# A change to a kernel

A Trainium2 kernel in raw Bass. Each change is traced through the code before it is run; then its result is given, and at the end why.

## The inputs

From the reference program:

~~~python
kernel_name = 'mk_hybrid_d1_jaxref_r8_fc5d6f'
~~~

The reference program's inputs, by name, type and shape:

~~~text
L0_attn_a_x: float32 [1, 2048, 128]
L0_attn_a_adaptive_scale: float32 [16]
L0_attn_a_Wq: float32 [1024, 128]
L0_attn_a_bq: float32 [1024]
L0_attn_a_Wk: float32 [1024, 128]
L0_attn_a_bk: float32 [1024]
L0_attn_a_Wv: float32 [1024, 128]
L0_attn_a_bv: float32 [1024]
L0_attn_a_Wo: float32 [128, 1024]
L0_attn_a_bo: float32 [128]
L0_attn_a_gamma: float32 [128]
L0_attn_a_beta: float32 [128]
L0_attn_b_w_aq: float32 [128, 8, 128]
L0_attn_b_w_ak: float32 [128, 8, 128]
L0_attn_b_w_av: float32 [128, 8, 128]
L0_attn_b_w_ao: float32 [8, 128, 128]
L0_ffn_W1: float32 [128, 512]
L0_ffn_b1: float32 [512]
L0_ffn_W2: float32 [512, 128]
L0_ffn_b2: float32 [128]
~~~

## The kernel

This version passes the check below. Parts that the changes do not touch are left out, as marked.

~~~python
from contextlib import ExitStack
import numpy as np
import concourse.bass as bass
from concourse import mybir
F32 = mybir.dt.float32
F32R = mybir.dt.float32r
F16 = mybir.dt.float16
I32 = mybir.dt.int32
ALU = mybir.AluOpType
ACT = mybir.ActivationFunctionType
X_AXIS = mybir.AxisListType.X
P = 128
T = 2048
D = 128
TILES = T // P
BLK = 512
BLOCKS = T // BLK
BT = BLK // P
EPS = 1e-5
HA, DA = 16, 64
SCALE_A = DA ** -0.5
ITER_A = HA // 2
# ... lines 23 to 25 left out
SLOTS_A = 4
LAG_A = 3
PR_SLOTS = 3
HEAD_STEPS = (0, 4)
MOVES = 6
RINGS_A = 3
WV_AT = 2 * DA
WCOL = WV_AT + DA
# ... lines 34 to 36 left out
HB, DB = 8, 128
# ... lines 38 to 45 left out
SLOTS_B = 4
PR_SLOTS_B = 3
INTER = 512
CH = INTER // P
SETTLE = [("y", 0), ("y", 1), ("y", 2), ("x", 0), ("x", 1), ("y", 3), ("x", 2), ("x", 3)]
SLOTS_LN = 8
# ... lines 52 to 57 stand in the diff
def ring_items_a(ul, step, first, last):
    hs, qb = divmod(ul, BLOCKS)
    ahead, at = (1, 2 * step + 4) if step < 6 else (2, 2 * step - 12)
# ... lines 61 to 69 left out
    if not (last and hs == 1) and qb < 3 and step in HEAD_STEPS:
        part = HEAD_STEPS.index(step)
# ... lines 72 to 84 left out
    for qb, steps in enumerate(PLAN_B):
        for step, words in enumerate(steps):
# ... lines 87 to 104 left out
    hs, qb = divmod(ul, BLOCKS)
    items = []
    for item in ITEMS_OF_PLAN_B[qb, step]:
# ... lines 108 to 110 left out
        if item[0] in ("turned", "output") and first and ul == 0:
# ... lines 112 to 117 left out
    hs, qb = divmod(ul, BLOCKS)
# ... lines 119 to 121 left out
RING_A = count_items(ring_items_a, UNITS_A, lambda ul: STEPS_A)
RING_A_LAST = count_items(ring_items_a, UNITS_A, lambda ul: STEPS_A, last=True)
LEAD_A = BLOCKS + 2 + 16 + 1 + 4
ROWS_LEAD = BLOCKS + 16
# ... lines 126 to 131 left out
SKIP = 2
END_A = LEAD_A - SKIP + 1 + (ITER_A - 1) * RING_A + RING_A_LAST + 2
# ... lines 134 to 152 left out
    for g, (it, ul, step) in enumerate(PLACES_B):
        items_at[g] = []
        for item in ring_items_b(ul, step, it == 0, it == ITER_B - 1):
# ... lines 156 to 172 left out
    it, ul, step = PLACES_B[g - delay]
    return [(it * 2 + ul // BLOCKS, n, item[1]) for n, item in ITEMS_B[g - delay] if item[0] == "project"]
def build(nc, x, adaptive_scale, Wq, bq, Wk, bk, Wv, bv, Wo, bo, gamma, beta,
          w_aq, w_ak, w_av, w_ao, W1, b1, W2, b2, rope_cos, rope_sin, out):
    ctx = ExitStack()
    with ctx:
        def sb(name, shape, dt=F32):
            return ctx.enter_context(nc.sbuf_tensor(name, shape, dt))
        def pb(name, shape):
            return ctx.enter_context(nc.psum_tensor(name, shape, F32))
        def sem(name):
            return ctx.enter_context(nc.semaphore(name))
        X = sb("X", [P, TILES, D])
        XN = sb("XN", [P, TILES, D])
        XNT = sb("XNT", [P, T])
# ... lines 188 to 204 stand in the diff
        F = sb("F", [P, 2, BLK])
        HS = sb("HS", [P, BLOCKS, BLK], F16)
        LS = sb("LS", [P, BLOCKS, BLK], F16)
        score0 = sb("score0", [P, HA])
        biases = sb("biases", [P, HA])
        bias_squares = sb("bias_squares", [P, HA])
        qk_sums = sb("qk_sums", [P, HA])
        qk_parts = sb("qk_parts", [P, 2, HA])
        qk_bound = sb("qk_bound", [P, 2, HA])
        qk_exp = sb("qk_exp", [P, 2, HA])
        qk_up = sb("qk_up", [P, 2, HA])
        qk_down = sb("qk_down", [P, 2, HA])
# ... lines 217 to 225 stand in the diff
        rowmask = sb("rowmask", [BT, BT, P])
        bo_b = sb("bo_b", [P, D])
        gamma_b = sb("gamma_b", [P, D])
        beta_b = sb("beta_b", [P, D])
        b2_b = sb("b2_b", [P, D])
# ... lines 231 to 240 left out
        ones_f = sb("ones_f", [P, P])
# ... lines 242 to 258 left out
        sraw = F[:, 1, P:P + HA]
        WH, WL = (SHARED[:, i * HA * WCOL // 2:(i + 1) * HA * WCOL // 2].bitcast(F16).rearrange(
            "p (h c) -> p h c", c=WCOL) for i in range(2))
        QKB = SHARED[:, HA * WCOL:HA * WCOL + HA]
        wo_at = HA * WCOL + HA
        WoT = SHARED[:, wo_at:wo_at + 8 * D].rearrange("p (j c) -> p j c", c=D)
        A2 = SHARED[:, wo_at + 8 * D:wo_at + 8 * D + T].rearrange("p (t c) -> p t c", c=D)
# ... lines 266 to 274 stand in the diff
        VBS = PAB[:, :].bitcast(F16).rearrange("p (a t c) -> p a t c", a=2, c=VB)
        w_scaled = PAB[:, half_ab:2 * half_ab].rearrange("p (h c) -> p h c", c=P)
        bv_wide = PAB[:, 0:8 * P].rearrange("p (j c) -> p j c", c=P)
        PRA = [PR[:, 0, :], PR[:, 1, :], VF[:, :, :].rearrange("p a q -> p (a q)")]
        PRB = [PR[:, 0, 0:BLK], PR[:, 0, BLK:2 * BLK], PBUF[:, 4 * BLK:5 * BLK]]
        PAH = PBUF[:, 0:2 * BLK].bitcast(F16).rearrange("p (s q) -> p s q", s=SLOTS_B)
        PAL = PBUF[:, 2 * BLK:4 * BLK].bitcast(F16).rearrange("p (s q) -> p s q", s=SLOTS_B)
# ... lines 282 to 290 left out
        RING = [pb(f"RING{i}", [P, BLK]) for i in range(2)]
        OO = pb("OO", [P, 2 * BLK])
        O = [OO[:, 0:BLK], OO[:, BLK:2 * BLK]]
        RING3 = [RING[0], RING[1], O[1]]
        QUARTER = [ST[i // 2][:, (i % 2) * BLK:(i % 2 + 1) * BLK] for i in range(4)]
        SB = [QUARTER[0], QUARTER[1]]
        OB = [(O[0], QUARTER[2]), (O[1], QUARTER[2])]
        TURN_B = [O[0], QUARTER[0], QUARTER[1], O[0]]
        RING3B = [RING[0], RING[1], QUARTER[3]]
# ... lines 300 to 303 left out
        fw_in = sem("fw_in")
        consts = sem("consts")
# ... lines 306 to 311 stand in the diff
        p_low_ready_b = sem("p_low_ready_b")
        vb_high = sem("vb_high")
# ... lines 314 to 327 left out
        wt_put = sem("wt_put")
# ... lines 329 to 335 left out
        wt_act = sem("wt_act")
# ... lines 337 to 352 left out
        bweights = sem("bweights")
# ... lines 354 to 360 left out
        def phase(n):
            s = Phase()
            s.ring_put = sem(f"ring_put_{n}")
            s.ring_taken = sem(f"ring_taken_{n}")
# ... lines 365 to 374 left out
        sa, sbb = phase("a"), phase("b")
# ... lines 376 to 378 left out
        def move_queries(eng, hs, blk):
            q = slice(blk * BLK, (blk + 1) * BLK)
            high, low = HS[:, blk, :], LS[:, blk, :]
            for dst, src in ((QL16[hs][0:DA, q], high[0:DA, :]), (QL16[hs][DA:P, q], low[0:DA, :]),
                             (QH16[hs][DA:P, q], high[0:DA, :])):
                eng.dma_start(dst, src).then_inc(parts_moved[blk], 16)
        def move_keys(eng, hs, blk, moved):
            q = slice(blk * BLK, (blk + 1) * BLK)
            high, low = HS[:, blk, :], LS[:, blk, :]
            for dst, src in ((KH16[hs][0:DA, q], high[DA:P, :]), (KH16[hs][DA:P, q], high[DA:P, :]),
                             (KL16[hs][DA:P, q], low[DA:P, :])):
                eng.dma_start(dst, src).then_inc(moved[blk], 16)
        block = ctx.enter_context(nc.Block())
        @block.sync
        def _(sp):
            xin = x[0].rearrange("(t p) c -> p t c", p=P)
            for b in range(BLOCKS):
                sp.dma_start(X[:, b * BT:(b + 1) * BT, :], xin[:, b * BT:(b + 1) * BT, :]).then_inc(x_in[b], 16)
            sp.dma_start(wqk_raw[0:DA, :, :], Wq.rearrange("(h d) c -> d h c", d=DA)).then_inc(w_in, 16)
            sp.dma_start(wqk_raw[DA:P, :, :], Wk.rearrange("(h d) c -> d h c", d=DA)).then_inc(w_in, 16)
            sp.dma_start(braw[:, 0:DA], bq.rearrange("(h d) -> h d", d=DA)).then_inc(w_in, 16)
            sp.dma_start(braw[:, DA:P], bk.rearrange("(h d) -> h d", d=DA)).then_inc(w_in, 16)
            sp.dma_start(sraw, adaptive_scale.partition_broadcast(P)).then_inc(w_in, 16)
            sp.dma_start(wv_raw, Wv.rearrange("(j p) c -> p j c", p=P)).then_inc(vw_in, 16)
            sp.dma_start(wo_raw, Wo.rearrange("p (j c) -> p j c", c=P)).then_inc(vw_in, 16)
            sp.dma_start(bv_col[:, :], bv.rearrange("(j p) -> p j", p=P), allow_slow_non_contiguous=True
                         ).then_inc(vw_in, 16)
            for dst, src in ((bo_b, bo), (gamma_b, gamma), (beta_b, beta), (b2_b, b2)):
                sp.dma_start(dst[:, :], src.partition_broadcast(P)).then_inc(c_in, 16)
            sp.dma_start(b1c[:, :], b1.rearrange("(j p) -> p j", p=P), allow_slow_non_contiguous=True
                         ).then_inc(fw_in, 16)
            sp.dma_start(W1s[:, :], W1).then_inc(fw_in, 16)
            sp.dma_start(W2s[:, :, :], W2.rearrange("(j p) n -> p j n", p=P)).then_inc(fw_in, 16)
            wait(sp, wt_put, 8)
# ... lines 413 to 418 stand in the diff
                sp.wait_ge(sa.ring_taken, blk + 1)
                move_keys(sp, 0, blk, keys_lead)
            for blk in range(1, BLOCKS):
                move_queries(sp, 0, blk)
            for g in range(ITER_A * G_A):
                head = g // STEPS_A // BLOCKS
                for n, item in ITEMS_A[g]:
                    if item[0] == "project":
                        sp.wait_ge(sa.ring_taken, n + 1)
                        wait(sp, sa.scores, head * BLOCKS * STEPS_A)
                        move_keys(sp, (head + 1) % 2, item[1], parts_moved)
                        move_queries(sp, (head + 1) % 2, item[1])
# ... lines 431 to 437 stand in the diff
                sp.dma_start(oout[:, b * BT:(b + 1) * BT, :], X[:, b * BT:(b + 1) * BT, :]).then_inc(out_done, 16)
            wait(sp, out_done, 16 * BLOCKS)
        @block.gpsimd
        def _(pool):
            tick = [0]
            def link(ins):
                tick[0] += 1
                ins.then_inc(pchain, 1)
                pool.wait_ge(pchain, tick[0])
# ... lines 447 to 465 left out
            for i in range(4):
                pool.wait_ge(wh_ready, i + 1)
                pool.tensor_tensor(WL[:, i * 4:i * 4 + 4, 0:P], w_scaled[:, i * 4:i * 4 + 4, :],
                                   WH[:, i * 4:i * 4 + 4, 0:P], ALU.subtract).then_inc(wl_ready, 1)
# ... lines 470 to 472 left out
            pool.tensor_tensor(bv_wide, bv_col[:, :].unsqueeze(2).broadcast_to((P, 8, P)),
                               vup[:, 0:1].unsqueeze(2).broadcast_to((P, 8, P)), ALU.mult).then_inc(bv_ready, 1)
# ... lines 475 to 482 left out
            pool.tensor_tensor(XN[:, :, :], XN[:, :, :], bo_b[:, :].unsqueeze(1).broadcast_to((P, TILES, D)),
                               ALU.add).then_inc(xbo, 1)
            pool.tensor_tensor(X[:, :, :], X[:, :, :], beta_b[:, :].unsqueeze(1).broadcast_to((P, TILES, D)),
                               ALU.add).then_inc(xbo, 1)
# ... lines 487 to 489 left out
            def scale_weights_b(head):
                pool.wait_ge(b_scaled, 1)
                pool.tensor_tensor(wb_tmp[:, head % 2, 0:2 * DB].rearrange("p (a c) -> p a c", c=DB),
                                   WQKB[:, head, :, :],
# ... lines 494 to 499 stand in the diff
                pool.tensor_tensor(WLB[:, head, :], wb_tmp[:, head % 2, :], WHB[:, head, :], ALU.subtract
                                   ).then_inc(wb_low, 1)
# ... lines 502 to 511 left out
            def add_b2(r, b):
                pool.wait_ge(xn_ready, (1 + 2 * r) * BLOCKS + b + 1)
                a = X[:, b * BT:(b + 1) * BT, :]
                pool.tensor_tensor(a, a, b2_b[:, :].unsqueeze(1).broadcast_to((P, BT, D)), ALU.add).then_inc(xb2, 1)
            half = DB // 2
            pool.wait_ge(wb_low, 1)
            for part, src in enumerate((WHB, WLB)):
                two = src[:, 0, 0:2 * DB].rearrange("p (a c) -> p a c", c=DB)
                pool.tensor_copy(swapped_b[:, part, :, 0:half], two[:, :, half:DB])
                pool.tensor_copy(swapped_b[:, part, :, half:DB], two[:, :, 0:half]).then_inc(swapped_ready, 1)
            for b in range(BLOCKS):
                add_b2(0, b)
            def rope_sum_b(j, item, f, swap):
                pool.wait_ge(sbb.ring_taken, item + 1)
                pool.tensor_tensor(f, f, swap, ALU.add).then_inc(sbb.rope_summed, 1)
            def low_b(hs, j, index, f):
                q = slice(j // 2 * BLK, (j // 2 + 1) * BLK)
                high, low = ((QH16, QL16), (KH16, KL16))[j % 2]
# ... lines 530 to 540 left out
            for g, (it, ul, step) in enumerate(PLACES_B):
# ... lines 542 to 544 left out
                pool.tensor_tensor(PAL[:, g % SLOTS_B, c0:BLK], PRB[g % PR_SLOTS_B][:, c0:BLK],
                                   PAH[:, g % SLOTS_B, c0:BLK], ALU.subtract).then_inc(p_low_ready_b, 1)
# ... lines 547 to 558 left out
        def _(act):
# ... lines 560 to 564 left out
            def transposed_block(n, bank):
                act.wait_ge(xnt_put, n + 1)
                b = n % BLOCKS
                act.activation(XNT[:, b * BLK:(b + 1) * BLK], bank, ACT.Copy).then_inc(xnt_ready, 1)
# ... lines 569 to 582 left out
            for half in range(2):
                act.activation(PAB[:, half * 8 * P:(half + 1) * 8 * P].rearrange("p (h c) -> p h c", c=P),
                               wqk_raw[:, half * 8:half * 8 + 8, :], ACT.Square, scale=16.0).then_inc(squared, 1)
# ... lines 586 to 588 left out
            def high_block(n, bank):
                act.wait_ge(xnt_put, n + 1)
                q = slice(n % BLOCKS * BLK, (n % BLOCKS + 1) * BLK)
                act.activation(XH[:, q], bank[:, :], ACT.Copy).then_inc(xh_ready, 1)
# ... lines 593 to 598 left out
            for b in range(2):
                high_block(2 + b, O[b])
                act.wait_ge(sa.ring_taken, b + 1)
                move_keys(act, 0, b, keys_lead)
            act.wait_ge(vscale_ready, 2)
            for i in range(2):
                act.wait_ge(wt_put, 4 + i + 1)
                act.activation(WH[:, i * 8:(i + 1) * 8, WV_AT:WCOL], QUARTER[i].rearrange("p (a c) -> p a c", c=DA),
                               ACT.Copy, scale=vup[:, 0:1]).then_inc(wv_high, 1)
            for i in range(2):
# ... lines 609 to 618 stand in the diff
                act.wait_ge(sa.scores, g + 1)
                head = u // BLOCKS
                scale = exp_scale[:, head:head + 1]
                act.activation(PRA[g % PR_SLOTS], ST[step % 2][:, :], ACT.Exp, scale=scale)
# ... lines 623 to 628 stand in the diff
                wait(act, ffn_put, r * BLOCKS + b - 1)
                act.activation(HID[b % 2][:, j, :], QUARTER[j], ACT.Relu, bias=b1c[:, j:j + 1]
                               ).then_inc(hid_ready, 1)
# ... lines 632 to 634 left out
            def high_weights_b(head):
                act.wait_ge(wb_put, head + 1)
                act.activation(WHB[:, head, :], wb_tmp[:, head % 2, :], ACT.Copy).then_inc(wb_high, 1)
# ... lines 638 to 672 left out
            def high_part_b(hs, j, index, scores_before, f):
# ... lines 674 to 676 left out
                high = (QH16, KH16)[j % 2]
                act.activation(high[hs][:, q], f, ACT.Copy).then_inc(sbb.high_ready, 1)
            def values_high_b(hs, part, bank, item):
                act.wait_ge(sbb.ring_put, item + 1)
                act.activation(VBS[:, hs, part * BT:(part + 1) * BT, V1B_AT:V2B_AT],
                               bank[:, :].rearrange("p (t c) -> p t c", c=DB), ACT.Copy).then_inc(vb_high, 1)
# ... lines 683 to 708 left out
            for g, (it, ul, step) in enumerate(PLACES_B):
# ... lines 710 to 712 left out
                scale = exp_scale_b[:, head:head + 1]
# ... lines 714 to 741 left out
        def _(dve):
            tick = [0]
            def link(ins):
                ins.then_inc(chain, 1)
                tick[0] += 1
                dve.wait_ge(chain, tick[0])
# ... lines 748 to 826 left out
            def power_of_two():
# ... lines 828 to 831 left out
                dve.tensor_scalar(vup[:, :].bitcast(I32), vexp[:, :].bitcast(I32), -1.0, float(204 << 23),
                                  ALU.mult, ALU.add).then_inc(vscale_ready, 1)
                dve.tensor_scalar(vdown[:, :].bitcast(I32), vexp[:, :].bitcast(I32), 1.0, float(50 << 23),
                                  ALU.mult, ALU.add).then_inc(vscale_ready, 1)
            def low_block(count, b, bank):
                dve.wait_ge(xh_ready, count)
                q = slice(b * BLK, (b + 1) * BLK)
                dve.tensor_tensor(XL[:, q], bank[:, :], XH[:, q], ALU.subtract).then_inc(xnt_ready, 1)
            scale_heads()
            for i in range(4):
                dve.wait_ge(wt_put, i + 1)
                dve.tensor_tensor(w_scaled[:, i * 4:i * 4 + 4, :].rearrange("p h (a c) -> p h a c", c=DA),
                                  QUARTER[i].rearrange("p (h a c) -> p h a c", a=2, c=DA),
                                  qk_table[:, i * 4:i * 4 + 4, :].unsqueeze(3).broadcast_to((P, 4, 2, DA)),
                                  ALU.mult).then_inc(wt_dve, 1)
            power_of_two()
            def take_projected_a(head, blk, bank, item):
                dve.wait_ge(sa.ring_put, item + 1)
# ... lines 850 to 854 left out
                dve.scalar_tensor_tensor(LS[:, blk, :], bank[:, :], bias, HS[:, blk, :],
                                         ALU.add, ALU.subtract).then_inc(sa.ring_taken, 1)
            def take_values_a(hs, half, bank, item):
                dve.wait_ge(sa.ring_put, item + 1)
# ... lines 859 to 861 left out
                dve.tensor_tensor(vp[:, :, V2_AT:VCOL], vf, vp[:, :, V1_AT:V2_AT], ALU.subtract
                                  ).then_inc(sa.ring_taken, 1)
            def take_max(s, bank, item, qt, c, width, chunks, last, unit):
                dve.wait_ge(s.ring_put, item + 1)
                dve.reduce_max(maxes[:, qt, c:c + 1], bank[:, 0:width], X_AXIS).then_inc(s.ring_taken, 1)
                if last:
                    dve.wait_ge(s.ring_taken, item + 1)
# ... lines 869 to 871 left out
            def take_max_a(bank, item, i, unit):
                dve.wait_ge(sa.ring_put, item + 1)
                dve.reduce_max(maxes[:, i // BLOCKS, i % BLOCKS:i % BLOCKS + 1], bank[:, :], X_AXIS
                               ).then_inc(sa.ring_taken, 1)
                if i == 15:
                    dve.wait_ge(sa.ring_taken, item + 1)
# ... lines 878 to 880 left out
            def take_rows(s, bank, item, dst, lift):
                dve.wait_ge(s.ring_put, item + 1)
                rows = bank[0:BT, 0:P].unsqueeze(1).broadcast_to((BT, BT, P))
                dve.scalar_tensor_tensor(dst.rearrange("p (a c) -> p a c", c=P), rows, lift, rowmask[:, :, :],
# ... lines 885 to 905 stand in the diff
                if part == 0:
                    link(dve.tensor_scalar(b_exp[:, :].bitcast(I32), b_bound[:, :].bitcast(I32), 1, 0x7F800000,
                                           ALU.arith_shift_right, ALU.bitwise_and))
                elif part == 1:
                    dve.tensor_scalar(b_up[:, :].bitcast(I32), b_exp[:, :].bitcast(I32), -1.0, float(199 << 23),
                                      ALU.mult, ALU.add)
                elif part == 2:
                    link(dve.tensor_scalar(b_down[:, :].bitcast(I32), b_exp[:, :].bitcast(I32), 1.0,
                                           float(55 << 23), ALU.mult, ALU.add))
# ... lines 915 to 929 stand in the diff
                o = O[0][:, 0:BT * V2_AT].rearrange("p (q c) -> p q c", c=V2_AT)
                link(dve.reciprocal(rden[:, :], o[:, :, 0]))
                dve.tensor_tensor(A2[:, qb * BT:(qb + 1) * BT, hs * DA:(hs + 1) * DA], o[:, :, V1_AT:V2_AT],
                                  rden[:, :].unsqueeze(2).broadcast_to((P, BT, DA)), ALU.mult
# ... lines 934 to 948 left out
            for c in range(BLOCKS):
# ... lines 950 to 952 left out
                if c == 1:
                    dve.wait_ge(c_in, 64)
                    dve.wait_ge(bo_put, 1)
                    dve.tensor_tensor(bo_b[:, :], bo_b[:, :], QUARTER[2][:, 0:D], ALU.add).then_inc(bo_ready, 1)
            take_rows(sa, RING3[ROWS_LEAD % 3], ROWS_LEAD, QH16[0][0:BT, 0:BLK], lifts[0:BT, 0:1])
            for half in range(2):
                n = VALUES_LEAD[half]
                take_values_a(0, half, RING3[n % 3], n)
# ... lines 961 to 976 stand in the diff
                        bound_heads_b(bank, n)
                    elif item[0] == "max":
# ... lines 979 to 985 left out
                    elif item[0] == "values":
                        take_values_a((head + 1) % 2, item[1], bank, n)
# ... lines 988 to 994 stand in the diff
                    if what == "x":
                        a = X[:, b * BT:(b + 1) * BT, :]
                        dve.wait_ge(y_ready, b + 1)
                        link(dve.tensor_tensor(a, a, XN[:, b * BT:(b + 1) * BT, :], ALU.add))
                    else:
                        dve.wait_ge(sa.ring_taken, END_A if b == 3 else END_A - 2)
# ... lines 1001 to 1007 left out
            normalise_a(UNITS_A - 1, ITER_A * UNITS_A)
            settle(3)
# ... lines 1010 to 1016 stand in the diff
            scale_and_shift(BLOCKS + 5)
            scale_and_shift(BLOCKS + 6)
# ... lines 1019 to 1026 left out
            def take_projected_b(j, bank, item, index):
                dve.wait_ge(sbb.ring_put, item + 1)
# ... lines 1029 to 1034 left out
                dve.tensor_tensor(SWAP[half:P, s, :], r[0:half, :], SIN[half:P, q], ALU.mult
                                  ).then_inc(sbb.ring_taken, 1)
# ... lines 1037 to 1047 left out
            def take_values_b(hs, part, bank, item, count):
                dve.wait_ge(vb_high, count)
                v = VBS[:, hs, part * BT:(part + 1) * BT, :]
                dve.tensor_tensor(v[:, :, V2B_AT:VB], bank[:, :].rearrange("p (t c) -> p t c", c=DB),
                                  v[:, :, V1B_AT:V2B_AT], ALU.subtract).then_inc(sbb.ring_taken, 1)
# ... lines 1053 to 1058 left out
            def take_block_b(b):
                for i in range(2):
                    j, item = 2 * b + i, PROJECT_AT[b] + 2 * i
                    q = slice(b * BLK, (b + 1) * BLK)
                    dve.wait_ge(sbb.ring_put, item + 1)
                    wait(dve, sbb.operands_ready, j - 3)
                    dve.tensor_tensor(F_LEAD[j % 4], RING3B[item % 3][:, :], COS[:, q], ALU.mult
                                      ).then_inc(sbb.ring_taken, 1)
                    dve.wait_ge(sbb.ring_put, item + 2)
                    dve.tensor_tensor(SWAP_LEAD[j % 4], RING3B[(item + 1) % 3][:, :], SIN[:, q], ALU.mult
                                      ).then_inc(sbb.ring_taken, 1)
# ... lines 1070 to 1076 left out
            dve.wait_ge(bweights, 16 * 6)
# ... lines 1078 to 1100 left out
            def take_settled(b, bank, item):
                dve.wait_ge(sbb.ring_put, item + 1)
                dve.tensor_copy(XNT[:, b * BLK:(b + 1) * BLK], bank[:, :]).then_inc(sbb.ring_taken, 1)
            for g, (it, ul, step) in enumerate(PLACES_B):
# ... lines 1105 to 1107 left out
                if place == 1:
                    dve.wait_ge(sbb.ring_taken, output_of_last_head_b(1) + 1)
# ... lines 1110 to 1115 left out
                for n, item in ITEMS_B[g]:
# ... lines 1117 to 1125 left out
                        take_rows(sbb, bank, n, MROW[0:BT, item[1] % 2, :], lifts_b[0:BT, h:h + 1])
                    elif item[0] == "project":
                        take_projected_b(item[1], bank, n, (head + 1) * 2 * BLOCKS + item[1])
# ... lines 1129 to 1146 stand in the diff
            for b in range(BLOCKS):
                take_ffn(1, b)
        @block.tensor
        def _(pe):
# ... lines 1151 to 1156 left out
            pe.transpose(RING[1][:, 0:HA], braw, ident[0:HA, 0:HA]).then_inc(bias_put, 1)
            for i in range(8):
# ... lines 1159 to 1174 left out
                src = (wqk_raw, wqk_raw, wqk_raw, wqk_raw, wv_raw, wv_raw, wo_raw, wo_raw)[i]
                at = (i if i < 4 else i % 2) * 4
# ... lines 1177 to 1179 left out
            def claim(s, item):
                wait(pe, s.ring_taken, item - 2)
            def claim_a(item):
                wait(pe, sa.ring_taken, item - RINGS_A + 1)
            def project_a(blk, item, head):
# ... lines 1185 to 1190 left out
                pe.matmul(bank[:, :], WH[:, head, 0:P], XL[:, q], start=False, stop=True).then_inc(sa.ring_put, 1)
            def values_a(half, item, head):
# ... lines 1193 to 1201 left out
                ins.then_inc(sa.ring_put, 1)
            def max_a(unit, i, item):
# ... lines 1204 to 1209 left out
                at = qb * BLK + qt * P
                pe.matmul(RING3[item % 3][:, :], QL16[head % 2][:, at:at + P], KH16[head % 2][:, c * BLK:(c + 1) * BLK],
                          start=True, stop=True).then_inc(sa.ring_put, 1)
            def rows_a(item, unit):
                claim_a(item)
                pe.wait_ge(sa.max_ready, unit + 1)
# ... lines 1216 to 1223 stand in the diff
                pe.wait_ge(s.max_ready, unit + 1)
                pe.transpose(bank[0:BT, 0:P], negmax[:, :], ident[:, :]).then_inc(s.ring_put, 1)
            def turned(s, bank, item, src, units_done):
                claim(s, item)
                pe.wait_ge(s.fourth_taken, units_done)
                pe.wait_ge(s.o_taken, units_done)
# ... lines 1230 to 1241 stand in the diff
                project_a(blk, blk, 0)
                pe.wait_ge(xn_ready, 2 + blk + 1)
                turn_block(2 + blk, 2 + blk, O[blk])
# ... lines 1245 to 1249 left out
            for c in range(BLOCKS):
# ... lines 1251 to 1255 left out
                if c == 1:
                    pe.wait_ge(wt_act, 2)
# ... lines 1258 to 1266 left out
            def pv_a(g, j):
# ... lines 1268 to 1274 left out
                for qt in range(BT):
                    at = j * BLK + qt * P
                    high, low = PA[:, step % SLOTS_A, at:at + P], PB[:, step % SLOTS_A, at:at + P]
                    o = O[0][:, qt * V2_AT:(qt + 1) * V2_AT]
                    pe.matmul(o, high, v[:, 0:V2_AT], start=(m == 0 and qt == 0), stop=False, skip_group_check=True)
                    pe.matmul(o[:, V1_AT:V2_AT], high, v[:, V2_AT:VCOL], start=False, stop=False,
                              skip_group_check=True)
                    ins = pe.matmul(o, low, v[:, 0:V2_AT], start=False, stop=(m == TILES - 1),
                                    skip_group_check=True)
                if j == 1:
# ... lines 1285 to 1295 stand in the diff
                for i in range(BT):
                    ins = pe.transpose(RING3[item % 3][:, i * P:(i + 1) * P], A2[:, qb * BT + i, :], ident[:, :])
                ins.then_inc(sa.ring_put, 1)
# ... lines 1299 to 1310 left out
            rows_item, turned_item = ROWS_LEAD, None
            def ring_item_a(n, item, u):
# ... lines 1313 to 1325 left out
                elif item[0] == "turned":
                    turned_a(n, (qb - 1) % BLOCKS, u)
                    turned_item = n
                else:
                    output_a(n, turned_item, (u - 1) // UNITS_A)
            for g in range(ITER_A * G_A):
                u, step = divmod(g, STEPS_A)
                head, qb = divmod(u, BLOCKS)
                if step == 0:
                    pe.wait_ge(sa.ring_taken, rows_item + 1)
# ... lines 1336 to 1413 left out
            def max_b(hs, qb, i, c, bank, item, head):
# ... lines 1415 to 1418 left out
                at = qb * BLK + i * P
# ... lines 1420 to 1426 left out
            def project_lead(b):
                pe.wait_ge(xnt_ready, 2 * BLOCKS + b + 1)
                q = slice(b * BLK, (b + 1) * BLK)
                for i in range(2):
# ... lines 1431 to 1434 left out
                    high, low = swapped_b[:, 0, i, :], swapped_b[:, 1, i, :]
# ... lines 1436 to 1481 left out
            def pv_b(g, half):
                it, ul, step = PLACES_B[g]
                hs, qb = divmod(ul, BLOCKS)
                if half == 0:
                    if step == 0:
                        pe.wait_ge(sbb.ring_taken, VALUES_OF_B[it * 2 + hs] + 1)
# ... lines 1488 to 1490 left out
                for qt in range(max(2 * half, step - BT * qb), 2 * half + 2):
                    if step == 0 and qt == 3:
                        wait(pe, sbb.fourth_taken, it * UNITS_B + ul)
                    bank, at = (OB[ul % 2][0], qt * V2B_AT) if qt < 3 else (OB[ul % 2][1], 0)
                    o = bank[:, at:at + V2B_AT]
                    tile = slice(qt * P, (qt + 1) * P)
                    high, low = PAH[:, g % SLOTS_B, tile], PAL[:, g % SLOTS_B, tile]
# ... lines 1498 to 1505 left out
            def settled_b(item, b):
# ... lines 1507 to 1510 left out
                ins.then_inc(sbb.ring_put, 1)
            turned_item_b = None
            def ring_item_b(n, item, it, ul):
# ... lines 1514 to 1527 left out
                elif item[0] == "turned":
                    turned(sbb, bank, n, AB, it * UNITS_B + ul)
                    turned_item_b = n
# ... lines 1531 to 1537 stand in the diff
                    scores_b(1)
                    for i, (qt, c) in enumerate(max_items_b(1)):
                        n = ROWS_LEAD_B + 1 + i
                        max_b(0, 1, qt, c, RING3B[n % 3], n, 0)
                    rows(sbb, RING3B[(LEAD_B - 1) % 3], LEAD_B - 1, 1)
# ... lines 1543 to 1559 left out
                    pv_b(g, half)
            n = END_B
            pe.wait_ge(sbb.ring_taken, settled_item_b(1) + 1)
# ... lines 1563 to 1569 stand in the diff
            for j in range(CH):
                hidden_part(1, 1, j)
            ffn_out(1, 0)
# ... lines 1573 to 1603 left out
~~~

## The check

Each version is built for the chip and then run in the instruction-level simulator with its race detector on. The run must end, and the outputs must be finite and agree with the reference within bounds. A version can fail by a data race, a semaphore race, a deadlock, NaN or inf, wrong values, a read of memory that it has not written, or a refusal by the build. The simulator fills memory that was never written with NaN and refuses most reads of bytes that still belong to an earlier tile. The race detector takes semaphore waits and drains, with what follows from them, as order. Queue order serves between TensorE's matmuls and transposes, except in the row-tile case below; on another engine it does not order a compute instruction's write after an earlier compute instruction's read, whatever the distance. It also counts as data races, when nothing orders them, two engines on one PSUM bank and 32-partition quadrant, reads included; two matmuls from different row tiles of one tiling mode into one bank and quadrant; and two Pool instructions in which different Q7 cores both read or both write the same 16 partitions, the cores being counted from each operand's start partition. A wait on an engine's compute instruction covers its earlier compute instructions. Most reads of SBUF or PSUM bytes last written under another tensor's name are refused, padding included.

## Change 1, to the kernel above

~~~diff
--- before.py
+++ after.py
@@ -52,6 +52,9 @@
 LIFT = float(np.log(2.0 ** 8))
 ROW_UNIT = 2.0 ** 15
 LIFT_B = float(np.log(2.0 ** 4))
+OUT_B = 3 * HB
+OUT_A = 4 * HB
+SCALES_B = 4 * HB + 1
 def steps_b(qb):
     return BT * (qb + 1)
 G_B = 2 * sum(steps_b(q) for q in range(BLOCKS))
@@ -188,17 +191,18 @@
         VP = sb("VP", [P, 2, TILES, VCOL], F16)
         PAB = sb("PAB", [P, TILES * VB])
         PBUF = sb("PBUF", [P, 3 * 2 * BLK])
-        WHB = sb("WHB", [P, HB, 3 * DB], F16)
-        WLB = sb("WLB", [P, HB, 3 * DB], F16)
-        wb_tmp = sb("wb_tmp", [P, 2, 3 * DB])
+        WHB = sb("WHB", [P, HB, 4 * DB], F16)
+        WLB = sb("WLB", [P, HB, 4 * DB], F16)
+        wb_tmp = sb("wb_tmp", [P, 2, 4 * DB])
         swapped_b = sb("swapped_b", [P, 2, 2, DB], F16)
-        b_sums = sb("b_sums", [P, 3 * HB])
-        b_bound = sb("b_bound", [P, 3 * HB])
-        b_exp = sb("b_exp", [P, 3 * HB])
-        b_up = sb("b_up", [P, 3 * HB])
-        b_down = sb("b_down", [P, 3 * HB])
+        b_sums = sb("b_sums", [P, SCALES_B])
+        b_bound = sb("b_bound", [P, SCALES_B])
+        b_exp = sb("b_exp", [P, SCALES_B])
+        b_up = sb("b_up", [P, SCALES_B])
+        b_down = sb("b_down", [P, SCALES_B])
         exp_scale_b = sb("exp_scale_b", [P, HB])
         lifts_b = sb("lifts_b", [P, HB])
+        back_b = sb("back_b", [P, HB])
         RAW = sb("RAW", [P, 4 * HA * DA])
         PR = sb("PR", [P, 2, 2 * BLK])
         VF = sb("VF", [P, 2, BLK])
@@ -217,9 +221,12 @@
         qk_table = sb("qk_table", [P, HA, 2])
         exp_scale = sb("exp_scale", [P, HA])
         lifts = sb("lifts", [P, HA])
-        AT = sb("AT", [P, BLK])
+        ATH = sb("ATH", [P, BLK], F16)
+        ATL = sb("ATL", [P, BLK], F16)
+        WOH = sb("WOH", [P, 8, D], F16)
+        WOL = sb("WOL", [P, 8, D], F16)
         AB = sb("AB", [P, BT, DB])
-        SHARED = sb("SHARED", [P, max(HA * WCOL + HA + 8 * D + T, 2 * T + HB * D)])
+        SHARED = sb("SHARED", [P, max(HA * WCOL + HA + 8 * D + T, 2 * T)])
         W1s = sb("W1s", [P, INTER])
         W2s = sb("W2s", [P, CH, D])
         ident = sb("ident", [P, P])
@@ -266,9 +273,9 @@
         XH, XL = XNT[:, 0:T // 2].bitcast(F16), XNT[:, T // 2:T].bitcast(F16)
         COS = SHARED[:, 0:T]
         SIN = SHARED[:, T:2 * T]
-        WAO = SHARED[:, 2 * T:2 * T + HB * D].rearrange("p (h c) -> p h c", c=D)
         WQKB = RAW[:, 0:HB * 2 * DB].rearrange("p (h a c) -> p h a c", a=2, c=DB)
         WVB = RAW[:, HB * 2 * DB:HB * 3 * DB].rearrange("p (h c) -> p h c", c=DB)
+        WAOB = RAW[:, HB * 3 * DB:HB * 4 * DB].rearrange("p (h c) -> p h c", c=DB)
         half_ab = SLOTS_A * BLK
         PA = PAB[:, 0:half_ab].bitcast(F16).rearrange("p (s q) -> p s q", s=SLOTS_A)
         PB = PAB[:, half_ab:2 * half_ab].bitcast(F16).rearrange("p (s q) -> p s q", s=SLOTS_A)
@@ -306,6 +313,8 @@
         b_squared = sem("b_squared")
         b_summed = sem("b_summed")
         b_scaled = sem("b_scaled")
+        wo_high = sem("wo_high")
+        wo_low = sem("wo_low")
         wb_put = sem("wb_put")
         wb_high = sem("wb_high")
         wb_low = sem("wb_low")
@@ -413,6 +422,7 @@
             sp.dma_start(WQKB[:, :, 0, :], w_aq).then_inc(bweights, 16)
             sp.dma_start(WQKB[:, :, 1, :], w_ak).then_inc(bweights, 16)
             sp.dma_start(WVB, w_av).then_inc(bweights, 16)
+            sp.dma_start(WAOB, w_ao.rearrange("h d m -> d h m")).then_inc(bweights, 16)
             sp.wait_ge(sa.ring_taken, 1)
             move_queries(sp, 0, 0)
             for blk in range(2, BLOCKS):
@@ -431,7 +441,6 @@
             wait(sp, sa.ring_taken, END_A)
             sp.dma_start(COS, rope_cos).then_inc(bweights, 16)
             sp.dma_start(SIN, rope_sin).then_inc(bweights, 16)
-            sp.dma_start(WAO, w_ao.rearrange("h d m -> d h m")).then_inc(bweights, 16)
             oout = out[0].rearrange("(t p) c -> p t c", p=P)
             for b in range(BLOCKS):
                 wait(sp, x_ready, BLOCKS + b + 1)
@@ -494,6 +503,9 @@
                                    b_up[:, 2 * head:2 * head + 2].unsqueeze(2).broadcast_to((P, 2, DB)), ALU.mult)
                 at = 2 * HB + head
                 pool.tensor_tensor(wb_tmp[:, head % 2, 2 * DB:3 * DB], WVB[:, head, :],
+                                   b_up[:, at:at + 1].broadcast_to((P, DB)), ALU.mult)
+                at = OUT_B + head
+                pool.tensor_tensor(wb_tmp[:, head % 2, 3 * DB:4 * DB], WAOB[:, head, :],
                                    b_up[:, at:at + 1].broadcast_to((P, DB)), ALU.mult).then_inc(wb_put, 1)
             def low_weights_b(head):
                 pool.wait_ge(wb_high, head + 1)
@@ -609,10 +621,13 @@
                 act.wait_ge(wt_put, 6 + i + 1)
                 act.activation(WoT[:, i * 4:i * 4 + 4, :], QUARTER[2 + i].rearrange("p (a c) -> p a c", c=P),
                                ACT.Copy, scale=vdown[:, 0:1]).then_inc(wt_act, 1)
-            act.wait_ge(bweights, 48)
-            for i in range(3):
+            act.activation(VF[:, :, :].rearrange("p a q -> p (a q)"), WoT.rearrange("p j c -> p (j c)"), ACT.Square,
+                           scale=float(np.sqrt(D))).then_inc(b_squared, 1)
+            act.wait_ge(bweights, 64)
+            for i in range(4):
                 part = slice(i * 8 * DB, (i + 1) * 8 * DB)
-                act.activation(PBUF[:, part], RAW[:, part], ACT.Square, scale=float(np.sqrt(D))).then_inc(b_squared, 1)
+                dst = PBUF[:, part] if i < 3 else wb_tmp[:, :, :].rearrange("p a c -> p (a c)")
+                act.activation(dst, RAW[:, part], ACT.Square, scale=float(np.sqrt(D))).then_inc(b_squared, 1)
             for g in range(ITER_A * G_A):
                 u, step = divmod(g, STEPS_A)
                 wait(act, p_low_ready, g - PR_SLOTS + 1)
@@ -623,6 +638,9 @@
                 wait(act, sa.pv, g - SLOTS_A + 1)
                 act.activation(PA[:, step % SLOTS_A, :], ST[step % 2][:, :], ACT.Exp, scale=scale
                                ).then_inc(sa.exps, 1)
+                if (u, step) == (4, 0):
+                    act.wait_ge(b_scaled, 1)
+                    act.activation(WOH[:, :, :], WoT, ACT.Copy, scale=b_up[:, OUT_A:OUT_A + 1]).then_inc(wo_high, 1)
             def relu(r, b, j):
                 n = (r * BLOCKS + b) * CH + j
                 act.wait_ge(hid_put, n + 1)
@@ -885,21 +903,23 @@
                                          ALU.add, ALU.mult).then_inc(s.ring_taken, 1)
             def take_turned(s, bank, item):
                 dve.wait_ge(s.ring_put, item + 1)
-                dve.tensor_copy(AT[:, :], bank[:, :]).then_inc(s.ring_taken, 1)
-            def take_turned_b(bank, item, head):
-                dve.wait_ge(sbb.ring_put, item + 1)
-                at = 2 * HB + head
-                dve.tensor_scalar(AT[:, :], bank[:, :], b_down[:, at:at + 1], None, ALU.mult
-                                  ).then_inc(sbb.ring_taken, 1)
+                link(dve.tensor_copy(ATH[:, :], bank[:, :]))
+                dve.tensor_tensor(ATL[:, :], bank[:, :], ATH[:, :], ALU.subtract).then_inc(s.ring_taken, 1)
             def sum_squares_b(i):
                 dve.wait_ge(b_squared, i + 1)
-                src = PBUF[:, i * 8 * DB:(i + 1) * 8 * DB].rearrange("p (h c) -> p h c", c=DB)
-                dve.tensor_reduce(b_sums[:, i * 8:(i + 1) * 8], src, X_AXIS, ALU.add).then_inc(b_summed, 1)
+                if i == 0:
+                    dve.tensor_reduce(b_sums[:, OUT_A:OUT_A + 1], VF[:, :, :].rearrange("p a q -> p (a q)"), X_AXIS,
+                                      ALU.add).then_inc(b_summed, 1)
+                else:
+                    i -= 1
+                    src = PBUF[:, i * 8 * DB:(i + 1) * 8 * DB] if i < 3 else wb_tmp[:, :, :].rearrange("p a c -> p (a c)")
+                    dve.tensor_reduce(b_sums[:, i * 8:(i + 1) * 8], src.rearrange("p (h c) -> p h c", c=DB), X_AXIS,
+                                      ALU.add).then_inc(b_summed, 1)
             def bound_heads_b(bank, item):
                 dve.wait_ge(sa.ring_put, item + 1)
                 qk = 2 * HB
                 dve.tensor_scalar(b_bound[:, 0:qk], bank[:, 0:qk], 4.0, 1e35, ALU.max, ALU.min)
-                dve.tensor_scalar(b_bound[:, qk:3 * HB], bank[:, qk:3 * HB], 1e-30, 1e35, ALU.max, ALU.min
+                dve.tensor_scalar(b_bound[:, qk:SCALES_B], bank[:, qk:SCALES_B], 1e-30, 1e35, ALU.max, ALU.min
                                   ).then_inc(sa.ring_taken, 1)
                 dve.wait_ge(sa.ring_taken, item + 1)
             def scale_heads_b(part):
@@ -915,15 +935,19 @@
                 else:
                     down = b_down[:, 0:2 * HB].rearrange("p (h a) -> p h a", a=2)
                     up = b_up[:, 0:2 * HB].rearrange("p (h a) -> p h a", a=2)
+                    dve.tensor_tensor(back_b[:, :], b_down[:, 2 * HB:3 * HB], b_down[:, OUT_B:OUT_B + HB], ALU.mult)
                     dve.scalar_tensor_tensor(exp_scale_b[:, :], down[:, :, 0], 1.0 / DB, down[:, :, 1], ALU.mult,
                                              ALU.mult)
                     dve.scalar_tensor_tensor(lifts_b[:, :], up[:, :, 0], LIFT_B * DB, up[:, :, 1], ALU.mult,
                                              ALU.mult).then_inc(b_scaled, 1)
-            def take_output(s, bank, item, acc, qb):
+            def take_output(s, bank, item, acc, qb, back):
                 dve.wait_ge(s.ring_put, item + 1)
-                a = acc[:, qb * BT:(qb + 1) * BT, :]
-                dve.tensor_tensor(a, a, bank[:, :].rearrange("p (a c) -> p a c", c=D),
-                                  ALU.add).then_inc(s.ring_taken, 1)
+                a = acc[:, qb * BT:(qb + 1) * BT, :].rearrange("p a c -> p (a c)")
+                dve.scalar_tensor_tensor(a, bank[:, :], back, a, ALU.mult, ALU.add).then_inc(s.ring_taken, 1)
+            def split_wo():
+                dve.wait_ge(wo_high, 1)
+                dve.scalar_tensor_tensor(WOL[:, :, :], WoT, b_up[:, OUT_A:OUT_A + 1], WOH[:, :, :], ALU.mult,
+                                         ALU.subtract).then_inc(wo_low, 1)
             def normalise_a(ul, units_done):
                 hs, qb = divmod(ul, BLOCKS)
                 dve.wait_ge(sa.pv, units_done * STEPS_A)
@@ -961,16 +985,20 @@
                 for i in (2 * half, 2 * half + 1):
                     n = MAX_LEAD[i]
                     take_max_a(RING3[n % 3], n, i, 1)
+            sum_squares_b(0)
             dve.wait_ge(xbo, 2)
+            back_a = b_down[:, OUT_A:OUT_A + 1]
             for g in range(ITER_A * G_A):
                 u, step = divmod(g, STEPS_A)
                 head, qb = divmod(u, BLOCKS)
                 if step == LAG_A and u:
                     normalise_a((u - 1) % UNITS_A, u)
-                if u == 2 and step in (5, 6, 7):
-                    sum_squares_b(step - 5)
+                if u == 2 and step in (4, 5, 6, 7):
+                    sum_squares_b(step - 3)
                 if u == 3 and step >= 4:
                     scale_heads_b(step - 4)
+                if (u, step) == (4, 2):
+                    split_wo()
                 for n, item in ITEMS_A[g]:
                     bank = RING3[n % 3]
                     if item[0] == "total":
@@ -988,7 +1016,7 @@
                     elif item[0] == "turned":
                         take_turned(sa, bank, n)
                     else:
-                        take_output(sa, bank, n, XN, (qb - 1) % BLOCKS)
+                        take_output(sa, bank, n, XN, (qb - 1) % BLOCKS, back_a)
             def settle(*places):
                 for i in places:
                     what, b = SETTLE[i]
@@ -1010,7 +1038,7 @@
             take_turned(sa, RING3[(END_A - 2) % 3], END_A - 2)
             settle(4)
             scale_and_shift(BLOCKS + 3)
-            take_output(sa, RING3[(END_A - 1) % 3], END_A - 1, XN, BLOCKS - 1)
+            take_output(sa, RING3[(END_A - 1) % 3], END_A - 1, XN, BLOCKS - 1, back_a)
             settle(5)
             scale_and_shift(BLOCKS + 4)
             settle(6)
@@ -1129,18 +1157,19 @@
                     elif item[0] == "values":
                         take_values_b(1 - hs, item[1], bank, n, (head + 1) * BLOCKS + item[1] + 1)
                     elif item[0] == "turned":
-                        take_turned_b(bank, n, head if qb else head - 1)
+                        take_turned(sbb, bank, n)
                     elif item[0] == "settled":
                         take_settled(item[1], bank, n)
                     else:
-                        take_output(sbb, bank, n, X, (qb - 1) % BLOCKS)
+                        h = head if qb else head - 1
+                        take_output(sbb, bank, n, X, (qb - 1) % BLOCKS, back_b[:, h:h + 1])
             n = END_B
             dve.wait_ge(sbb.ring_taken, n)
             last_ln(2)
             normalise_b(UNITS_B - 1, ITER_B * G_B)
-            take_turned_b(RING3B[n % 3], n, HB - 1)
+            take_turned(sbb, RING3B[n % 3], n)
             normalise(4 * BLOCKS + 2, 2)
-            take_output(sbb, RING3B[(n + 1) % 3], n + 1, X, BLOCKS - 1)
+            take_output(sbb, RING3B[(n + 1) % 3], n + 1, X, BLOCKS - 1, back_b[:, HB - 1:HB])
             dve.wait_ge(sbb.ring_taken, n + 2)
             last_ln(3)
             normalise(4 * BLOCKS + 3, 3)
@@ -1216,8 +1245,8 @@
                 pe.transpose(RING3[item % 3][0:BT, 0:P], negmax[:, :], ident[:, :]).then_inc(sa.ring_put, 1)
             def total_b(item):
                 claim_a(item)
-                pe.wait_ge(b_summed, 3)
-                pe.matmul(RING3[item % 3][:, 0:3 * HB], ones_f[:, :], b_sums[:, :], start=True, stop=True
+                pe.wait_ge(b_summed, 5)
+                pe.matmul(RING3[item % 3][:, 0:SCALES_B], ones_f[:, :], b_sums[:, :], start=True, stop=True
                           ).then_inc(sa.ring_put, 1)
             def rows(s, bank, item, unit):
                 claim(s, item)
@@ -1230,12 +1259,18 @@
                 for i in range(BT):
                     ins = pe.transpose(bank[:, i * P:(i + 1) * P], src[:, i, :], ident[:, :])
                 ins.then_inc(s.ring_put, 1)
-            def output(s, bank, item, w, turned_item):
+            def output_parts(bank, high, low):
+                for i in range(BT):
+                    o, q = bank[:, i * D:(i + 1) * D], slice(i * P, (i + 1) * P)
+                    pe.matmul(o, ATH[:, q], high, start=True, stop=False)
+                    pe.matmul(o, ATH[:, q], low, start=False, stop=False)
+                    ins = pe.matmul(o, ATL[:, q], high, start=False, stop=True)
+                return ins
+            def output(s, bank, item, head, turned_item):
                 claim(s, item)
                 pe.wait_ge(s.ring_taken, turned_item + 1)
-                for i in range(BT):
-                    ins = pe.matmul(bank[:, i * D:(i + 1) * D], AT[:, i * P:(i + 1) * P], w, start=True, stop=True)
-                ins.then_inc(s.ring_put, 1)
+                w = slice(3 * DB, 4 * DB)
+                output_parts(bank, WHB[:, head, w], WLB[:, head, w]).then_inc(s.ring_put, 1)
             pe.wait_ge(vscale_ready, 2)
             for blk in range(2):
                 pe.wait_ge(xnt_ready, blk + 1)
@@ -1285,11 +1320,9 @@
                     ins.then_inc(sa.pv, 1)
             def output_a(item, turned_item, pair):
                 claim_a(item)
+                pe.wait_ge(wo_low, 1)
                 pe.wait_ge(sa.ring_taken, turned_item + 1)
-                for i in range(BT):
-                    ins = pe.matmul(RING3[item % 3][:, i * D:(i + 1) * D], AT[:, i * P:(i + 1) * P], WoT[:, pair, :],
-                                    start=True, stop=True)
-                ins.then_inc(sa.ring_put, 1)
+                output_parts(RING3[item % 3], WOH[:, pair, :], WOL[:, pair, :]).then_inc(sa.ring_put, 1)
             def turned_a(item, qb, units_done):
                 claim_a(item)
                 pe.wait_ge(a2_ready, units_done)
@@ -1531,7 +1564,7 @@
                 elif item[0] == "settled":
                     settled_b(n, item[1])
                 else:
-                    output(sbb, bank, n, WAO[:, head if qb else head - 1, :], turned_item_b)
+                    output(sbb, bank, n, head if qb else head - 1, turned_item_b)
             for g, (it, ul, step) in enumerate(PLACES_B):
                 if g == 0:
                     scores_b(0)
@@ -1563,7 +1596,7 @@
             hidden_part(1, 0, 0)
             turned(sbb, RING3B[n % 3], n, AB, ITER_B * UNITS_B)
             hidden_part(1, 0, 1)
-            output(sbb, RING3B[(n + 1) % 3], n + 1, WAO[:, HB - 1, :], n)
+            output(sbb, RING3B[(n + 1) % 3], n + 1, HB - 1, n)
             hidden_part(1, 0, 2)
             pe.wait_ge(sbb.ring_taken, n + 2)
             hidden_part(1, 0, 3)
~~~

### Trace

1. The hunks, in order.
   - Constants: OUT_B=24, OUT_A=32, SCALES_B=33.
   - Buffers: WHB, WLB and wb_tmp widen from 3*DB to 4*DB; b_* widen from 24 to 33; back_b, ATH, ATL, WOH and WOL are new; AT goes; SHARED loses its WAO term.
   - Views: WAO goes; WAOB = RAW[:, 3072:4096].
   - Semaphores: wo_high, wo_low.
   - SP: the w_ao load moves up behind WVB.
   - Pool: scale_weights_b gains a third product.
   - ACT: a Square of WoT into VF, a wait for bweights 64, four squares instead of three, and WOH at (u, step) = (4, 0).
   - DVE: take_turned splits into ATH and ATL; five sums; bounds to column 33; back_b; take_output with a scale; split_wo at (4, 2); sum_squares_b(0) before the loop.
   - PE: total_b waits for 5 and is 33 wide; output_parts uses three fp16 matmuls per quarter; output_a waits on wo_low.

2. Shapes. RAW is 4*HA*DA = 4096 floats and HB*4*DB = 4096, so WAOB fits exactly. SHARED: HA*WCOL = 16*192 = 3072, plus 16 + 1024 + 2048 = 6160. The other arm was 5120 and is now 4096, so the size is unchanged at 6160. wb_tmp is 2*512 = 1024 floats, which is what square i=3 writes. Sums for i = 0..3 after the decrement fill columns 0:8, 8:16, 16:24 and 24:32, and OUT_A is column 32: all 33 columns of `b_sums` are written before total_b reads them under `pe.wait_ge(b_summed, 5)`. Growth per partition is about 9 KiB; with many allocations left out, the total cannot be formed.

3. Load of WAOB. Does the DMA overwrite bytes still in use? It follows `wait(sp, wt_put, 8)`, and the src tuple for i=6, 7 is wo_raw, so the eight PE transposes are complete. Other readers of that part of RAW are not printed. bweights holds 4 loads before the loop, so 64 means all four. COS and SIN are issued only after `wait(sp, sa.ring_taken, END_A)`, far past the ACT wait; the total of six loads still matches `dve.wait_ge(bweights, 16 * 6)`.

4. The new ACT Square. Immediately in front of it stand, for i = 0 and 1:
   `act.wait_ge(wt_put, 6 + i + 1)`
   `act.activation(WoT[:, i * 4:i * 4 + 4, :], QUARTER[2 + i]..., ACT.Copy, scale=vdown[:, 0:1]).then_inc(wt_act, 1)`
   The next instruction on the same queue is
   `act.activation(VF..., WoT.rearrange("p j c -> p (j c)"), ACT.Square, ...)`.
   It reads all 1024 columns of WoT. Is the read ordered after the two writes? The producer raises wt_act to 1 and then 2, but ACT waits on neither value; the printed wait on it is PE's `pe.wait_ge(wt_act, 2)`. The old next line, `act.wait_ge(bweights, 48)`, preceded squares of RAW, not of WoT; the new `act.wait_ge(bweights, 64)` stands after the Square and concerns DMAs in any case.

5. Can queue order carry it? The check takes waits and drains as order and gives queue order only to TensorE. In the Trainium skill, the VectorE page says that a same-engine read after a write is not made safe by the pipeline flush, and names a ScalarE accumulator output used by the next op's scale as read stale. That ScalarE case is narrower than this one, but nothing on the page lends order to a ScalarE read of a tensor just written. The kernel itself waits at such places elsewhere: `link(dve.tensor_copy(ATH...))` before ATL, and `pool.wait_ge(wb_low, 1)` before Pool copies WLB that Pool wrote.

6. Could another wait imply it? Between the i=1 Copy and the Square there is no instruction. For the i=0 half, the only intervening wait is `wt_put` 8, raised by a PE transpose of wo_raw into QUARTER[3]; for it to cover the i=0 Copy, PE would need to have waited for wt_act 1 first, and those PE lines are left out. For the i=1 half (WoT columns 512:1024) no wait can exist, since the Copy is directly followed by the read. So the read of WoT[:, 4:8, :] is unordered with its write on every schedule.

7. VF. DVE's sum_squares_b(0) waits for b_squared 1, so the Square is complete before the reduce. ACT writes PRA[2], which is VF, at g=2; its wait is `sa.scores` 3. LEAD_A = 4+2+16+1+4 = 27. If step 0 holds items 27 to 29, item 30 in step 1 needs ring_taken 28, that is item 27, which DVE takes after the reduce. Whether scores(2) follows that claim lies in lines left out, so this place stays open and carries no finding.

8. b_squared and wb_tmp. ACT raises b_squared 1 to 5; DVE at u=2, steps 4 to 7, calls indices 1 to 4 and waits for 2 to 5. Pool overwrites wb_tmp only after `pool.wait_ge(b_scaled, 1)`, which DVE raises at (3, 7), after its reduce at (2, 7). The third product's increment wb_put covers the earlier ones on Pool for `act.wait_ge(wb_put, head + 1)`.

9. The WOH chain. ACT at (4, 0) waits for b_scaled 1, raised at u=3, so b_up column 32 is ready. DVE at (4, 2) waits for wo_high; ACT reaches it without needing work from DVE past (4, 0), apart from ring items taken earlier. PE waits for wo_low before the first output_a; the first pair is normalised in unit 4, which is taken at (5, 3), so the order has no cycle. WOL writes fp16 from `WoT` times b_up minus WOH, one scalar and two SBUF tensors, all legal.

10. output_parts. Each of the four quarters opens with start=True and closes before the next opens, so a cleared bit in the bank costs nothing finished. ATH and ATL are both covered by ring_taken turned_item + 1, since ATL follows the link. Their next overwrite comes after DVE takes the output item, which waits for PE's last matmul. take_output has one PSUM operand. back_b is written at part 3 after `link` on b_down, and its columns 16:24 times 24:32 undo both weight scales.

11. Weighing. Step 7 is only a possibility. Step 6 is certain: ACT reads WoT directly behind its own write with no wait on wt_act. It is met before the main loop starts. The forecast is that the race detector stops the version there, as a read after write on ScalarE that nothing orders.

Verdict before the run: it fails with a data race (chance of passing: 10 in 100).

### Result

The version failed with a data race.

~~~text
RaceCondition: Single-core race (core 0)
READ(SHARED) without proper synchronization with prior op WRITE(SHARED) which is Activation instruction #40, but this READ is only synchronized with Activation instructions through #30.
Prior Instruction I-3518 : ACT Activation wait:S[wt_put]>=7 out=[dt.float32@SHARED_set+3088:[[6160, 128], [1, 512]]] in=[dt.float32@ST1_set:[[1024, 128], [1, 512]], 0, dt.float32@vdown_set:[[1, 128], [1, 1]], 0] func=ActivationFunctionType.Copy  update:S[wt_act]++1
Current Instruction I-3521 : ACT Activation out=[dt.float32@VF_set:[[1024, 128], [1, 1024]]] in=[dt.float32@SHARED_set+3088:[[6160, 128], [1, 1024]], 0, 11.313708498984761, 0] func=ActivationFunctionType.Square  update:S[b_squared]++1
~~~

## Trying a fix

Steps 4 to 6 found this fault. `SHARED_set+3088` is WoT (3072 + 16): I-3521 is the new Square, I-3518 one of the two ScalarE Copies behind it, here instruction #40, while the Square is synchronized only through #30. A repair must supply `wt_act` 2 before it. Step 7's open reuse of VF gets a wait too.

~~~diff
--- before.py
+++ after.py
@@ -622,4 +622,5 @@
                 act.activation(WoT[:, i * 4:i * 4 + 4, :], QUARTER[2 + i].rearrange("p (a c) -> p a c", c=P),
                                ACT.Copy, scale=vdown[:, 0:1]).then_inc(wt_act, 1)
+            act.wait_ge(wt_act, 2)
             act.activation(VF[:, :, :].rearrange("p a q -> p (a q)"), WoT.rearrange("p j c -> p (j c)"), ACT.Square,
                            scale=float(np.sqrt(D))).then_inc(b_squared, 1)
@@ -635,4 +636,6 @@
                 head = u // BLOCKS
                 scale = exp_scale[:, head:head + 1]
+                if g == 2:
+                    act.wait_ge(b_summed, 1)
                 act.activation(PRA[g % PR_SLOTS], ST[step % 2][:, :], ACT.Exp, scale=scale)
                 wait(act, sa.pv, g - SLOTS_A + 1)
~~~

The two printed increments make `wt_act` 2 when both halves of WoT are written, so the Square is ordered. At g = 2 the wait on `b_summed` 1 puts DVE's read of VF before the Exp into PRA[2]. DVE reaches that sum after the lead items, which likely need no third Exp, so a deadlock is improbable. No space is added. Left-out users of VF or of RAW from column 3072, and the space total, remain the larger risks. Chance of passing: 66 in 100.

The patched version passed the check.

The run confirms the wait on `wt_act`: with it the version passes in the simulator; it was not run on a chip. That wait cures the race between the Copies and the Square. The wait at `g == 2` was not tested alone and rests on a guess at left-out PE lines; it may order more than needed. The try says that a repair must supply `wt_act` 2; by the check's rule a drain between the Copies and the Square would serve as well. The change is otherwise kept whole.

## Why change 1 failed

The deciding rule, from the check and the message, is that order comes from semaphore waits or drains; issue order on ACT did not count. Before the change the next printed ACT lines squared RAW, and PE, which uses `WoT` in its matmuls, had its own `pe.wait_ge(wt_act, 2)`. The second increment also covers the first Copy.

Harm on a chip is unclear. The Trainium skill's VectorE page reports stale same-engine reads, including a ScalarE accumulator output used as the next op's scale, and says one intervening DVE op removed them. The Square here meets the first half one Copy later, and the second half 512 columns into its stream, so it differs from those cases. Not run on a chip.

The trace in hindsight. Steps 4 to 6 decided it, and they hold. Step 6 held the i=1 half certain and left the i=0 half open, because PE lines are left out; the message names the i=0 half, so no hidden wait covered it. Step 7 left open whether ACT could write VF before DVE had summed it. The patched version has a wait at that place, so its pass does not settle whether the order was already there. The space total that step 2 could not form fits, since the patched version builds, and the other readers of RAW that step 3 could not see brought no fault in its run.

To carry over. When a change adds a ScalarE instruction that reads a tensor which ScalarE itself wrote just before, look between them for a drain, or for a wait on an increment by the write itself or by a later ScalarE compute instruction; an increment that only another engine waits for gives this read no order, unless ScalarE then waits for something that follows from that engine's wait.
